# A change to a kernel

A Trainium2 kernel in raw Bass. Each change is traced through the code before it is run; then its result is given, and at the end why.

## The inputs

The reference program's inputs, by name, type and shape:

~~~text
L0_attn_resid_pre: float32 [8, 512, 256]
L0_attn_Wq: float32 [2048, 256]
L0_attn_Wk: float32 [2048, 256]
L0_attn_Wv: float32 [2048, 256]
L0_attn_Wo: float32 [256, 2048]
L0_ffn_weight: float32 [256, 256]
L0_ffn_scale: float32 [256]
L1_attn_Wq: float32 [256, 256]
L1_attn_Wk: float32 [256, 256]
L1_attn_Wv: float32 [256, 256]
L1_attn_Wo: float32 [256, 256]
L1_attn_rms_w: float32 [256]
L1_ffn_router_weight: float32 [8, 256]
L1_ffn_gate_up_proj: float32 [8, 352, 256]
L1_ffn_down_proj: float32 [8, 256, 176]
L1_ffn_sh_gate_w: float32 [704, 256]
L1_ffn_sh_up_w: float32 [704, 256]
L1_ffn_sh_down_w: float32 [256, 704]
L1_ffn_shared_gate_w: float32 [1, 256]
~~~

## The kernel

This version passes the check below. Parts that the changes do not touch are left out, as marked.

~~~python
from contextlib import ExitStack
import numpy as np
import concourse.bass as bass
from concourse import mybir
F32 = mybir.dt.float32
F32R = mybir.dt.float32r
ALU = mybir.AluOpType
ACT = mybir.ActivationFunctionType
AX = mybir.AxisListType
P = 128
D = 256
KC = D // P
S = 512
T = S // P
H0 = 16
DH = 128
PAIRS = H0 // 2
CLIP = 1024.0
MASKED = 1e30
BIG = 3e38
PASSES = ((1, 0), (0, 1), (0, 0))
HI, LO = 0, 1
class Space:
    def __init__(self, nc, stack, prefix):
        self.nc, self.stack, self.prefix = nc, stack, prefix
    def sb(self, name, shape, dt=F32):
        return self.stack.enter_context(self.nc.sbuf_tensor(self.prefix + name, shape, dt))
    def ps(self, name, shape, dt=F32):
        return self.stack.enter_context(self.nc.psum_tensor(self.prefix + name, shape, dt))
    def sem(self, name):
        return self.stack.enter_context(self.nc.semaphore(self.prefix + name))
def softmax_attention(nc, x_tokens, x_t, w_heads, slopes, y_scratch):
    batches = x_tokens.shape[0] - 1
    with ExitStack() as stack:
        m = Space(nc, stack, "attention_")
        w_qk = m.sb("w_qk", [P, H0 * 2 * 2 * KC * DH], F32R)
        w_v = [m.sb(f"w_v_{x}", [P, KC, H0 * DH], F32R) for x in ("hi", "lo")]
        w_o = [m.sb(f"w_o_{x}", [P, H0 * D], F32R) for x in ("hi", "lo")]
        split_weights(nc, w_heads, w_qk, w_v, w_o)
        attend(nc, m, batches, x_tokens, x_t, slopes, y_scratch, w_qk, w_v, w_o)
def split_weights(nc, w_heads, w_qk, w_v, w_o):
    SLOTS = 4
    QK, V, O = 2 * KC * DH, KC * DH, D
    with ExitStack() as stack:
        m = Space(nc, stack, "attention_split_")
        raw = [m.sb(f"raw_{i}", [P, QK + V + O]) for i in range(SLOTS)]
        loaded = [m.sem(f"raw_loaded_{i}") for i in range(SLOTS)]
        high_done = m.sem("w_high_done")
        low_done = m.sem("w_low_done")
        block = stack.enter_context(nc.Block())
        def parts(h, part):
            yield w_qk[:, (2 * h + part) * QK:(2 * h + part + 1) * QK], 0, QK
            yield w_v[part][:, :, h * DH:(h + 1) * DH], QK, V
            yield w_o[part][:, h * O:(h + 1) * O], QK + V, O
        def piece(i, at, n):
            r = raw[i][:, at:at + n]
            return r.rearrange("p (c n) -> p c n", c=KC) if n == V and at == QK else r
        @block.sync
        def _(sp):
            for h in range(H0):
                if h >= SLOTS:
                    sp.wait_ge(low_done, h - SLOTS + 1)
                sp.dma_start(raw[h % SLOTS][:], w_heads[h]).then_inc(loaded[h % SLOTS], 16)
        @block.scalar
        def _(act):
            for h in range(H0):
                act.wait_ge(loaded[h % SLOTS], 16 * (h // SLOTS + 1))
                for n, (dst, at, size) in enumerate(parts(h, HI)):
                    last = act.activation(dst, piece(h % SLOTS, at, size), ACT.Copy)
                last.then_inc(high_done, 1)
        @block.vector
        def _(dve):
            for h in range(H0):
                dve.wait_ge(high_done, h + 1)
                for (dst, at, size), (high, _, _) in zip(parts(h, LO), parts(h, HI)):
                    last = dve.tensor_tensor(dst, piece(h % SLOTS, at, size), high.bitcast(F32), ALU.subtract)
                last.then_inc(low_done, 1)
def attend(nc, m, batches, x_tokens, x_t, slopes, y_scratch, w_qk, w_v, w_o):
    QK = 2 * KC * DH
    stage = [m.sb(f"w_stage_{s}", [P, 2, 2, KC, DH], F32R) for s in "ab"]
    xt_raw = m.sb("xt_raw", [P, KC, S])
    xt = [m.sb(f"xt_{x}", [P, KC, S], F32R) for x in ("hi", "lo")]
    y = m.sb("y_tokens", [P, T, D])
    q = [[m.sb(f"q_{s}_{x}", [P, S], F32R) for x in ("hi", "lo")] for s in "ab"]
    k = [[m.sb(f"k_{s}_{x}", [P, S], F32R) for x in ("hi", "lo")] for s in "ab"]
    v = [m.sb(f"v_{x}", [P, T, 2 * DH], F32R) for x in ("hi", "lo")]
    z = [m.sb(f"z_{x}", [P, S], F32R) for x in ("hi", "lo")]
    pt = [m.sb(f"probs_t_{x}", [P, T, S], F32R) for x in ("hi", "lo")]
    WIDTH = [(t + 1) * P for t in range(T)]
    AT = [sum(WIDTH[:t]) for t in range(T)]
    probs = m.sb("probs", [P, sum(WIDTH)])
    distance = m.sb("distance", [P, S])
    bias = [m.sb(f"bias_{s}", [P, S]) for s in "ab"]
    slope = m.sb("slope", [P, H0])
    ident = m.sb("ident", [P, P])
    count = bias[0][:].bitcast(mybir.dt.int32)
    zeros = m.sb("zeros", [P, 2], F32R)
    low = m.sb("lowest", [P, 2 * T])
    total = m.sb("total", [P, 2 * T])
    inverse = m.sb("inverse", [P, 2 * T])
    scores = [m.ps(f"scores_{i}", [P, S]) for i in range(2)]
    turned = [m.ps(f"turned_{i}", [P, S]) for i in range(2)]
    proj = [m.ps(f"proj_{i}", [P, S]) for i in range(2)]
    out = [m.ps(f"out_{i}", [P, 2, D]) for i in range(2)]
    consts = m.sem("consts")
    stage_in = [m.sem(f"stage_{s}_in") for s in "ab"]
    xt_in, x_in = m.sem("xt_in"), m.sem("x_in")
    xt_high, xt_split = m.sem("xt_high"), m.sem("xt_split")
    proj_ready, proj_high, proj_low = m.sem("proj_ready"), m.sem("proj_high"), m.sem("proj_low")
    scores_ready, scores_clipped = m.sem("scores_ready"), m.sem("scores_clipped")
    biased, exp_done, inverse_done = m.sem("biased"), m.sem("exp_done"), m.sem("inverse_done")
    dve_passed, pool_passed = m.sem("dve_passed"), m.sem("pool_passed")
    bias_ready, probs_ready = m.sem("bias_ready"), m.sem("probs_ready")
    turned_ready, turned_high, turned_low = m.sem("turned_ready"), m.sem("turned_high"), m.sem("turned_low")
    out_ready, y_ready, y_stored = m.sem("out_ready"), m.sem("y_ready"), m.sem("y_stored")
    STEP = 8
    Q_B, K_B, V_0, V_1, Z_A, Q_A, K_A, Z_B = range(STEP)
    AHEAD = 2
    FREE = 2
    HEAD_UNIT = STEP // 2
    block = m.stack.enter_context(nc.Block())
    def numbers(eng, b, i):
        return eng.snap(b * (PAIRS * STEP) + i * STEP)
    @block.sync
    def _(sp):
        def weights(head):
            return w_qk[:, bass.ds(head * (2 * QK), 2 * QK)]
        def load_stage(slot, src):
            dst = stage[slot][:].rearrange("p a b c d -> p (a b c d)")
            sp.dma_start(dst.bitcast(F32), src.bitcast(F32)).then_inc(stage_in[slot], 16)
        def tokens(dram):
            return dram.rearrange("(t p) d -> p t d", p=P)
        sp.dma_start(xt_raw[:], x_t[0]).then_inc(xt_in, 16)
        load_stage(0, weights(0))
        load_stage(1, weights(1))
        sp.dma_start(slope[:], slopes).then_inc(consts, 16)
        sp.dma_start(y[:], tokens(x_tokens[0])).then_inc(x_in, 16)
        def step(n, next_a, next_b):
            sp.wait_ge(proj_ready, n + 2)
            load_stage(0, weights(next_a))
            sp.wait_ge(proj_ready, n + AHEAD + K_B + 1)
            load_stage(1, weights(next_b))
        with sp.Fori(0, batches) as b:
            sp.wait_ge(xt_split, b + 1)
            sp.dma_start(xt_raw[:], x_t[b + 1]).then_inc(xt_in, 16)
            with sp.Fori(0, PAIRS - 1) as i:
                step(numbers(sp, b, i), 2 * i + 2, 2 * i + 3)
            step(numbers(sp, b, PAIRS - 1), 0, 1)
            sp.wait_ge(y_ready, b + 1)
            sp.dma_start(tokens(y_scratch[b]), y[:]).then_inc(y_stored, 16)
            sp.wait_ge(y_stored, 16 * b + 16)
            sp.dma_start(y[:], tokens(x_tokens[b + 1])).then_inc(x_in, 16)
        sp.wait_ge(xt_in, 16 * (batches + 1))
        sp.wait_ge(x_in, 16 * (batches + 1))
        for s in range(2):
            sp.wait_ge(stage_in[s], 16 * (batches * PAIRS + 1))
    @block.gpsimd
    def _(pool):
        pool.memset(ident[:], 0.0).then_inc(consts, 1)
        pool.memset(zeros[:].bitcast(F32), 0.0).then_inc(consts, 1)
        pool.iota(count[:], pattern=[[-1, S]], base=S - P, channel_multiplier=0).then_inc(consts, 1)
        pool.wait_ge(consts, 16 + 3)
        pool.affine_select(ident[:], ident[:], compare_op=ALU.not_equal, fill=1.0, base=0,
                           pattern=[[-1, P]], channel_multiplier=1).then_inc(consts, 1)
        pool.tensor_copy(distance[:], count[:]).then_inc(consts, 1)
        pool.wait_ge(consts, 16 + 5)
        pool.affine_select(distance[:], distance[:], compare_op=ALU.is_ge, fill=MASKED, base=S - P,
                           pattern=[[-1, S]], channel_multiplier=1).then_inc(consts, 1)
        pool.wait_ge(consts, 16 + 6)
        def head_bias(slot, head):
            s = slope[:, bass.ds(head, 1)].broadcast_to([P, S])
            pool.tensor_tensor(bias[slot][:], distance[:], s, ALU.mult).then_inc(bias_ready, HEAD_UNIT)
        def normalise(tile, slot):
            for t in range(T):
                pool.wait_ge(inverse_done, tile + t + 1)
                pool.sem_inc(pool_passed, 1)
                p = probs[:, AT[t]:AT[t] + WIDTH[t]]
                pool.tensor_scalar(p, p, inverse[:, slot * T + t:slot * T + t + 1], 1.0,
                                   ALU.mult, ALU.mult).then_inc(probs_ready, 1)
        head_bias(0, 0)
        head_bias(1, 1)
        normalise(0, 0)
        def step(n, next_a, next_b):
            pool.wait_ge(biased, n + T)
            head_bias(0, next_a)
            normalise(n + T, 1)
            pool.wait_ge(biased, n + 2 * T)
            head_bias(1, next_b)
            normalise(n + 2 * T, 0)
        with pool.Fori(0, batches) as b:
            with pool.Fori(0, PAIRS - 1) as i:
                step(numbers(pool, b, i), 2 * i + 2, 2 * i + 3)
            step(numbers(pool, b, PAIRS - 1), 0, 1)
    @block.tensor
    def _(pe):
        def projection(unit, slot, which):
            for n, (a, b) in enumerate((p, c) for c in range(KC) for p in PASSES):
                last = pe.matmul(proj[unit % 2][:], stage[slot][:, a[0], which, b], xt[a[1]][:, b],
                                 start=(n == 0), stop=(n == 3 * KC - 1))
            last.then_inc(proj_ready, 1)
        def values(half, col):
            for t in range(2):
                at = (2 * half + t) * P
                for n, (a, c) in enumerate((p, c) for c in range(KC) for p in PASSES):
                    last = pe.matmul(proj[half][:, t * 2 * DH:(t + 1) * 2 * DH], xt[a[0]][:, c, at:at + P],
                                     w_v[a[1]][:, c, bass.ds(col, 2 * DH)],
                                     start=(n == 0), stop=(n == 3 * KC - 1))
            last.then_inc(proj_ready, 1)
        def score_tile(slot, t):
            for n, a in enumerate(PASSES):
                last = pe.matmul(scores[t % 2][:, 0:WIDTH[t]], q[slot][a[0]][:, t * P:(t + 1) * P],
                                 k[slot][a[1]][:, 0:WIDTH[t]], start=(n == 0), stop=(n == 2))
            last.then_inc(scores_ready, 1)
        def turn(tile, tiles=range(T)):
            for t in tiles:
                pe.wait_ge(probs_ready, tile + t + 1)
                pe.wait_ge(turned_low, tile + t - 1 + FREE)
                for c in range(t + 1):
                    last = pe.transpose(turned[t % 2][:, c * P:(c + 1) * P],
                                        probs[:, AT[t] + c * P:AT[t] + (c + 1) * P], ident[:])
                last.then_inc(turned_ready, 1)
        def attended(unit, slot):
            for c in range(T):
                for n, a in enumerate(PASSES):
                    last = pe.matmul(proj[unit % 2][:, c * P:S], v[a[0]][:, c, slot * DH:(slot + 1) * DH],
                                     pt[a[1]][:, c, c * P:S], start=(c == 0 and n == 0),
                                     stop=(c == T - 1 and n == 2))
            last.then_inc(proj_ready, 1)
        def project_out(col, tiles=range(T)):
            for t in tiles:
                for a in PASSES:
                    last = pe.matmul(out[t // 2][:, t % 2], z[a[0]][:, t * P:(t + 1) * P],
                                     w_o[a[1]][:, bass.ds(col, D)], start=False, stop=False,
                                     skip_group_check=True)
            return last
        def clear_out():
            for bank in out:
                pe.matmul(bank[:, 0, 0:2], w_qk[:, 0:P], zeros[:], start=True, stop=True,
                          skip_group_check=True)
        def free_bank(n, unit):
            pe.wait_ge(proj_low, n + AHEAD + unit - 1)
        pe.wait_ge(consts, 16 + 6)
        pe.wait_ge(xt_split, 1)
        pe.wait_ge(stage_in[0], 16)
        projection(0, 0, 0)
        projection(1, 0, 1)
        clear_out()
        pe.wait_ge(proj_low, 2)
        for t in range(T):
            if t >= 2:
                pe.wait_ge(scores_clipped, t - 1)
            score_tile(0, t)
        def step(b, n, i, last_pair):
            def scores_of(slot, tile, tiles):
                for t in tiles:
                    pe.wait_ge(scores_clipped, tile + t - 1)
                    score_tile(slot, t)
            pe.wait_ge(stage_in[1], 2 * n + 16)
            for unit, which in ((Q_B, 0), (K_B, 1)):
                free_bank(n, unit)
                projection(unit, 1, which)
            free_bank(n, V_0)
            values(0, i * (2 * DH))
            turn(n)
            free_bank(n, V_1)
            values(1, i * (2 * DH))
            pe.wait_ge(proj_low, n + AHEAD + K_B + 1)
            scores_of(1, n + T, (0, 1))
            free_bank(n, Z_A)
            pe.wait_ge(proj_low, n + AHEAD + V_1 + 1)
            pe.wait_ge(turned_low, n + T + FREE)
            attended(Z_A, 0)
            scores_of(1, n + T, (2, 3))
            pe.wait_ge(stage_in[0], 2 * n + 32)
            if last_pair:
                pe.wait_ge(xt_split, b + 2)
            for unit, which in ((Q_A, 0), (K_A, 1)):
                free_bank(n, unit)
                projection(unit, 0, which)
            turn(n + T, (0, 1))
            pe.wait_ge(proj_low, n + AHEAD + Z_A + 1)
            project_out(i * (2 * D), (0, 1))
            turn(n + T, (2, 3))
            project_out(i * (2 * D), (2, 3))
            pe.wait_ge(proj_low, n + AHEAD + K_A + 1)
            scores_of(0, n + 2 * T, (0, 1))
            free_bank(n, Z_B)
            pe.wait_ge(turned_low, n + 2 * T + FREE)
            attended(Z_B, 1)
            scores_of(0, n + 2 * T, (2, 3))
            pe.wait_ge(proj_low, n + AHEAD + Z_B + 1)
            last = project_out(i * (2 * D) + D)
            if last_pair:
                last.then_inc(out_ready, 1)
        with pe.Fori(0, batches) as b:
            with pe.Fori(0, PAIRS - 1) as i:
                step(b, numbers(pe, b, i), i, False)
            step(b, numbers(pe, b, PAIRS - 1), PAIRS - 1, True)
            pe.wait_ge(y_ready, b + 1)
            clear_out()
    NEGATIVE_SCALE = -1.0 / DH ** 0.5
    def unit_target(number, unit):
        bank = proj[number % 2][:]
        if unit in (V_0, V_1):
            t = 2 * (unit - V_0)
            return bank.rearrange("p (t n) -> p t n", t=2), [x[:, t:t + 2] for x in v], 1.0
        if unit in (Q_A, Q_B):
            return bank, [x[:] for x in q[unit == Q_B]], NEGATIVE_SCALE
        if unit in (K_A, K_B):
            return bank, [x[:] for x in k[unit == K_B]], 1.0
        return bank, [x[:] for x in z], 1.0
    @block.scalar
    def _(act):
        def split_x(b):
            act.wait_ge(xt_in, 16 * b + 16)
            act.activation(xt[HI][:], xt_raw[:], ACT.Copy).then_inc(xt_high, 1)
        def unit_high(number, unit, before=0):
            bank, dst, scale = unit_target(number, unit)
            act.wait_ge(proj_ready, before + number + 1)
            act.activation(dst[HI], bank, ACT.Copy, scale=scale).then_inc(proj_high, 1)
        def exponentials(tile, slot, t):
            act.wait_ge(biased, tile + t + 1)
            p = probs[:, AT[t]:AT[t] + WIDTH[t]]
            c = slot * T + t
            act.activation(p, p, ACT.Exp, bias=low[:, c:c + 1], scale=-1.0,
                           accum_out=total[:, c:c + 1]).then_inc(exp_done, 1)
        def turned_to_high(tile):
            for t in range(T):
                act.wait_ge(turned_ready, tile + t + 1)
                act.activation(pt[HI][:, 0:t + 1, t * P:(t + 1) * P],
                               turned[t % 2][:, 0:WIDTH[t]].rearrange("p (c n) -> p c n", c=t + 1),
                               ACT.Copy).then_inc(turned_high, 1)
        split_x(0)
        for number, unit in enumerate((Q_A, K_A)):
            unit_high(number, unit)
        for t in range(T):
            exponentials(0, 0, t)
        def step(b, n, last_pair):
            unit_high(AHEAD + Q_B, Q_B, n)
            unit_high(AHEAD + K_B, K_B, n)
            unit_high(AHEAD + V_0, V_0, n)
            turned_to_high(n)
            unit_high(AHEAD + V_1, V_1, n)
            if last_pair:
                split_x(b + 1)
            exponentials(n + T, 1, 0)
            exponentials(n + T, 1, 1)
            unit_high(AHEAD + Z_A, Z_A, n)
            exponentials(n + T, 1, 2)
            unit_high(AHEAD + Q_A, Q_A, n)
            exponentials(n + T, 1, 3)
            unit_high(AHEAD + K_A, K_A, n)
            turned_to_high(n + T)
            exponentials(n + 2 * T, 0, 0)
            exponentials(n + 2 * T, 0, 1)
            unit_high(AHEAD + Z_B, Z_B, n)
            exponentials(n + 2 * T, 0, 2)
            exponentials(n + 2 * T, 0, 3)
        with act.Fori(0, batches) as b:
            with act.Fori(0, PAIRS - 1) as i:
                step(b, numbers(act, b, i), False)
            step(b, numbers(act, b, PAIRS - 1), True)
    @block.vector
    def _(dve):
        def split_x(b):
            dve.wait_ge(xt_high, b + 1)
            dve.tensor_tensor(xt[LO][:], xt_raw[:], xt[HI][:].bitcast(F32), ALU.subtract).then_inc(xt_split, 1)
        def unit_low(number, unit, before=0):
            bank, dst, scale = unit_target(number, unit)
            dve.wait_ge(proj_high, before + number + 1)
            high = dst[HI].bitcast(F32)
            if scale == 1.0:
                dve.tensor_tensor(dst[LO], bank, high, ALU.subtract).then_inc(proj_low, 1)
            else:
                dve.scalar_tensor_tensor(dst[LO], bank, scale, high, ALU.mult, ALU.subtract).then_inc(proj_low, 1)
        def clip(tile, t, first=False):
            dve.wait_ge(scores_ready, tile + t + 1)
            if not first:
                dve.wait_ge(turned_ready, tile + t - T + 1)
            dve.tensor_scalar(probs[:, AT[t]:AT[t] + WIDTH[t]], scores[t % 2][:, 0:WIDTH[t]], CLIP, -CLIP,
                              ALU.min, ALU.max).then_inc(scores_clipped, 1)
        def add_bias(tile, slot, t, biases):
            if t == 0:
                dve.wait_ge(bias_ready, biases)
            dve.wait_ge(scores_clipped, tile + t + 1)
            dve.sem_inc(dve_passed, 1)
            p = probs[:, AT[t]:AT[t] + WIDTH[t]]
            c = slot * T + t
            dve.tensor_tensor_reduce(p, p, bias[slot][:, S - WIDTH[t]:S], 1.0, BIG, ALU.add, ALU.min,
                                     low[:, c:c + 1]).then_inc(biased, 1)
        def invert(tile, slot, t):
            dve.wait_ge(exp_done, tile + t + 1)
            c = slot * T + t
            dve.reciprocal(inverse[:, c:c + 1], total[:, c:c + 1]).then_inc(inverse_done, 1)
        def turned_to_low(tile):
            for t in range(T):
                dve.wait_ge(turned_high, tile + t + 1)
                dst = [x[:, 0:t + 1, t * P:(t + 1) * P] for x in pt]
                dve.tensor_tensor(dst[LO], turned[t % 2][:, 0:WIDTH[t]].rearrange("p (c n) -> p c n", c=t + 1),
                                  dst[HI].bitcast(F32), ALU.subtract).then_inc(turned_low, 1)
        def softmax(tile, slot, biases, between, first=False):
            clip(tile, 0, first)
            clip(tile, 1, first)
            add_bias(tile, slot, 0, biases)
            add_bias(tile, slot, 1, biases)
            invert(tile, slot, 0)
            invert(tile, slot, 1)
            between[0]()
            clip(tile, 2, first)
            clip(tile, 3, first)
            add_bias(tile, slot, 2, biases)
            add_bias(tile, slot, 3, biases)
            invert(tile, slot, 2)
            between[1]()
            invert(tile, slot, 3)
            between[2]()
        def nothing():
            pass
        dve.engine_nop().then_inc(turned_low, FREE)
        split_x(0)
        for number, unit in enumerate((Q_A, K_A)):
            unit_low(number, unit)
        softmax(0, 0, HEAD_UNIT, (nothing, nothing, nothing), first=True)
        def step(b, n, last_pair):
            unit_low(AHEAD + Q_B, Q_B, n)
            unit_low(AHEAD + K_B, K_B, n)
            unit_low(AHEAD + V_0, V_0, n)
            turned_to_low(n)
            unit_low(AHEAD + V_1, V_1, n)
            if last_pair:
                split_x(b + 1)
            softmax(n + T, 1, n + 2 * HEAD_UNIT, (lambda: unit_low(AHEAD + Z_A, Z_A, n),
                                                  lambda: unit_low(AHEAD + Q_A, Q_A, n),
                                                  lambda: unit_low(AHEAD + K_A, K_A, n)))
            turned_to_low(n + T)
            softmax(n + 2 * T, 0, n + 3 * HEAD_UNIT, (lambda: unit_low(AHEAD + Z_B, Z_B, n), nothing, nothing))
        with dve.Fori(0, batches) as b:
            with dve.Fori(0, PAIRS - 1) as i:
                step(b, numbers(dve, b, i), False)
            step(b, numbers(dve, b, PAIRS - 1), True)
            dve.wait_ge(x_in, 16 * b + 16)
            dve.wait_ge(out_ready, b + 1)
            for half in range(2):
                part = y[:, 2 * half:2 * half + 2]
                last = dve.tensor_tensor(part, out[half][:], part, ALU.add)
            last.then_inc(y_ready, 1)
H1 = 16
E1 = D // H1
PAD = 32
BLOCKS = H1 * PAD // P
PER_BLOCK = H1 // BLOCKS
LN_EPS, RMS_EPS, NORM_EPS = 1e-5, 1e-5, 1e-7
MAX_NORM = 0.99
EXPERTS = 8
I_MOE, I_SHARED = 176, 704
ROWS = P // EXPERTS
E_CHUNKS = I_MOE // ROWS
S_CHUNKS = -(-I_SHARED // P)
CHUNKS = E_CHUNKS + S_CHUNKS
SHARED = [c % 3 == 2 or c == CHUNKS - 1 for c in range(CHUNKS)]
assert sum(SHARED) == S_CHUNKS
ROUTER = 10
GU = 2 * KC * P
def block_one(nc, y_scratch, weights, tables, result):
    with ExitStack() as stack:
        m = Space(nc, stack, "block_one_")
        resident = dict(
            gate_up=[m.sb(f"gate_up_{x}", [P, CHUNKS, 2, KC, P], F32R) for x in ("hi", "lo")],
            down=[m.sb(f"down_{x}", [P, CHUNKS, D], F32R) for x in ("hi", "lo")],
            qkv=[m.sb(f"qkv_{x}", [P, KC, 3 * D], F32R) for x in ("hi", "lo")],
            router=[m.sb(f"router_{x}", [P, KC, ROUTER], F32R) for x in ("hi", "lo")],
        )
        split_block_one(nc, weights, resident)
        block_one_layers(nc, m, y_scratch, weights, tables, resident, result)
def split_block_one(nc, weights, resident):
    SLOTS = 4
    pieces = []
    for c in range(CHUNKS):
        pieces.append((weights["gate_up"][c], *[x[:, c] for x in resident["gate_up"]]))
        pieces.append((weights["down"][c], *[x[:, c] for x in resident["down"]]))
    for c in range(KC):
        pieces.append((weights["qkv"][:, c], *[x[:, c] for x in resident["qkv"]]))
    pieces.append((weights["router"], *[x[:] for x in resident["router"]]))
    with ExitStack() as stack:
        m = Space(nc, stack, "block_one_split_")
        raw = [m.sb(f"raw_{i}", [P, 3 * D]) for i in range(SLOTS)]
        loaded = [m.sem(f"raw_loaded_{i}") for i in range(SLOTS)]
        high_done, low_done = m.sem("w_high_done"), m.sem("w_low_done")
        block = stack.enter_context(nc.Block())
        def flat(ap):
            names = "abcd"[:len(ap.shape) - 1]
            return ap if len(names) == 1 else ap.rearrange(f"p {' '.join(names)} -> p ({' '.join(names)})")
        @block.sync
        def _(sp):
            for n, (src, high, _) in enumerate(pieces):
                if n >= SLOTS:
                    sp.wait_ge(low_done, n - SLOTS + 1)
                src, size = flat(src), flat(high).shape[1]
                sp.dma_start(raw[n % SLOTS][:, 0:size], src).then_inc(loaded[n % SLOTS], 16)
        @block.scalar
        def _(act):
            for n, (_, high, _) in enumerate(pieces):
                high = flat(high)
                act.wait_ge(loaded[n % SLOTS], 16 * (n // SLOTS + 1))
                act.activation(high, raw[n % SLOTS][:, 0:high.shape[1]], ACT.Copy).then_inc(high_done, 1)
        @block.vector
        def _(dve):
            for n, (_, high, low) in enumerate(pieces):
                high, low = flat(high), flat(low)
                dve.wait_ge(high_done, n + 1)
                dve.tensor_tensor(low, raw[n % SLOTS][:, 0:high.shape[1]], high.bitcast(F32),
                                  ALU.subtract).then_inc(low_done, 1)
def block_one_layers(nc, m, y_scratch, weights, tables, resident, result):
    batches = result.shape[0]
    gate_up, down, qkv, router = (resident[x] for x in ("gate_up", "down", "qkv", "router"))
    ffn_w = m.sb("ffn_w", [P, KC, D])
    ffn_scale = m.sb("ffn_scale", [P, D])
    wo = m.sb("wo", [P, KC, D])
    rms_w = m.sb("rms_w", [P, KC])
    cos, sin = m.sb("cos", [P, T, E1]), m.sb("sin", [P, T, E1])
    decay = m.sb("decay", [P, PER_BLOCK, BLOCKS * P])
    q_decay, k_decay = m.sb("q_decay", [P, H1]), m.sb("k_decay", [P, H1])
    own_head = m.sb("own_head", [P, PER_BLOCK * E1])
    chunk_decay = m.sb("chunk_decay", [P, BLOCKS, PER_BLOCK * E1])
    spread = m.sb("spread", [P, 2, P])
    ident = m.sb("ident", [P, P])
    descending = m.sb("descending", [P, T, EXPERTS])
    power = m.sb("power", [P, 2, T])
    x1 = m.sb("x1", [P, T, D])
    x2 = m.sb("x2", [P, T, D])
    x3 = m.sb("x3", [P, T, D])
    masked = m.sb("masked_scores", [P, PER_BLOCK, BLOCKS * P])
    x1t = masked[:, 0:KC]
    total = masked[:, KC:].rearrange("p a (b d) -> p (a b) d", d=D)
    x2_squares = total
    x2t = [m.sb(f"x2t_{x}", [P, KC, S], F32R) for x in ("hi", "lo")]
    x3t = [m.sb(f"x3t_{x}", [P, KC, S], F32R) for x in ("hi", "lo")]
    qk = m.sb("qk", [P, 2 * H1, E1])
    swapped = m.sb("swapped", [P, 2 * H1, E1])
    qk_pad = m.sb("qk_pad", [P, 2 * H1, PAD])
    kd_pad = m.sb("kd_pad", [P, H1, PAD])
    v = m.sb("v", [P, D])
    qt, kt = m.sb("qt", [P, BLOCKS * P]), m.sb("kt", [P, BLOCKS * P])
    state = m.sb("state", [P, BLOCKS, PER_BLOCK * E1])
    faded = m.sb("faded", [P, BLOCKS, PER_BLOCK * E1])
    update = m.sb("update", [P, BLOCKS, PER_BLOCK * E1])
    attn = m.sb("attn", [P, D])
    attn_t = m.sb("attn_t", [P, KC, P])
    junk = m.sb("junk", [P, D])
    stats, moments = m.sb("stats", [P, T, 6]), m.sb("moments", [P, T, 2])
    variance, inverse = m.sb("variance", [P, T]), m.sb("inverse", [P, T])
    squares = m.sb("squares", [P, T])
    norm = m.sb("norm", [P, 8, T])
    attn_squares, attn_inverse = m.sb("attn_squares", [P, T]), m.sb("attn_inverse", [P, T])
    logits = m.sb("logits", [P, T, ROUTER])
    pick = m.sb("pick", [P, 5, T, EXPERTS])
    best = m.sb("best", [P, 8, T])
    mix = m.sb("mix", [P, T, EXPERTS + 1])
    mix_t = m.sb("mix_t", [EXPERTS + 1, S])
    share = [m.sb(f"share_{x}", [P, S]) for x in ("experts", "shared")]
    SLOTS = 2
    hidden = [m.sb(f"hidden_{i}", [P, S]) for i in range(SLOTS)]
    hidden_split = [[m.sb(f"hidden_{x}_{i}", [P, S], F32R) for x in ("hi", "lo")] for i in range(SLOTS)]
    BANKS = 4
    bank = [m.ps(f"bank_{i}", [P, 512]) for i in range(BANKS)]
    gate_bank, up_bank = m.ps("gate_bank", [P, S]), m.ps("up_bank", [P, S])
    out = [m.ps(f"out_{i}", [P, 2, D]) for i in range(2)]
    loaded, consts = m.sem("loaded"), m.sem("consts")
    bank_ready = [m.sem(f"bank_{i}_ready") for i in range(BANKS)]
    bank_taken = [m.sem(f"bank_{i}_taken") for i in range(BANKS)]
    gate_ready, gate_taken = m.sem("gate_ready"), m.sem("gate_taken")
    up_ready, up_taken = m.sem("up_ready"), m.sem("up_taken")
    y_in, result_out = m.sem("y_in"), m.sem("result_out")
    stats_done, inverse_done = m.sem("stats_done"), m.sem("inverse_done")
    x1_done, x2_done, x3_done = m.sem("x1_done"), m.sem("x2_done"), m.sem("x3_done")
    turned_x1 = m.sem("turned_x1")
    x2t_high, x2t_split, x3t_high, x3t_split = (m.sem(x) for x in ("x2t_high", "x2t_split", "x3t_high", "x3t_split"))
    scaled, squares_done, norms_done, norm_floored, tanh_done = (
        m.sem(x) for x in ("scaled", "squares_done", "norms_done", "norm_floored", "tanh_done"))
    qk_copied, v_copied, swapped_done, rotated, kd_done = (
        m.sem(x) for x in ("qk_copied", "v_copied", "swapped_done", "rotated", "kd_done"))
    qt_done, kt_done, masked_done = m.sem("qt_done"), m.sem("kt_done"), m.sem("masked_done")
    state_ready, state_faded, update_done = m.sem("state_ready"), m.sem("state_faded"), m.sem("update_done")
    attn_done, attn_squared, attn_inverse_done, attn_t_done = (
        m.sem(x) for x in ("attn_done", "attn_squared", "attn_inverse_done", "attn_t_done"))
    gap_done, exp_done, mix_done, mix_t_done, share_done = (
        m.sem(x) for x in ("gap_done", "exp_done", "mix_done", "mix_t_done", "share_done"))
    tanh_gate, product_done, weighted, hidden_high, hidden_low = (
        m.sem(x) for x in ("tanh_gate", "product_done", "weighted", "hidden_high", "hidden_low"))
    x3_kept = m.sem("x3_kept")
    down_done, moe_done, result_ready = m.sem("down_done"), m.sem("moe_done"), m.sem("result_ready")
    front_chain, back_chain = m.sem("front_chain"), m.sem("back_chain")
    pool_chain, final_chain = m.sem("pool_chain"), m.sem("final_chain")
    final_stats, final_inverse = m.sem("final_stats"), m.sem("final_inverse")
    dve_passed, pool_passed = m.sem("dve_passed"), m.sem("pool_passed")
    X1T, FFN, X2T = 0, 2, 4
    TILE = 6
    QK_, V_, QT, KT, SCORES, MIXED, UPDATE, ATTN_T, OUT = 0, 1, 2, 3, 4, 8, 9, 10, 11
    PER_TILE = 12
    X3T = TILE + T * PER_TILE
    USES = X3T + KC
    PER_BANK = USES // BANKS
    RESULT_FREE = 17
    assert USES % BANKS == 0
    def at(t, use):
        return TILE + t * PER_TILE + use
    def bank_of(use):
        return bank[use % BANKS]
    def wait_bank(eng, b, use):
        eng.wait_ge(bank_ready[use % BANKS], b * PER_BANK + (use // BANKS + 1))
    def wait_free(eng, b, use):
        eng.wait_ge(bank_taken[use % BANKS], b * PER_BANK + (use // BANKS + 1))
    GATE_LOGITS, GATE_SHARE, UP_MIX, UP_SHARE = 0, 2, 1, 2
    MOE_USES = CHUNKS + 2
    def gate_use(c):
        return c + 2 if c else 1
    def up_use(c):
        return c + 2 if c else 0
    AHEAD_OF = [1, 6, 2, 8] + T * [0, 2, 2, 1, 2, 1]
    ROUTING_STEPS = 5
    EXPERT_STEPS = ROUTING_STEPS + 3 * (CHUNKS - 1) + 1
    def interleave(layers, experts):
        for n in AHEAD_OF:
            for _ in range(n):
                next(experts)
            next(layers)
        for _ in range(EXPERT_STEPS - 1 - sum(AHEAD_OF)):
            next(experts)
        for part in (layers, experts):
            for _ in part:
                pass
    def alone(part):
        for _ in part:
            pass
# ... lines 635 to 640 left out
    LOADED = 16 * len(loads)
# ... lines 642 to 644 left out
        def tokens(dram):
            return dram.rearrange("(t p) d -> p t d", p=P)
# ... lines 647 to 649 left out
        def store(b):
            sp.wait_ge(result_ready, b + 1)
            sp.dma_start(tokens(result[b]), total[:]).then_inc(result_out, 16)
# ... lines 653 to 659 left out
    def _(pool):
# ... lines 661 to 664 left out
        def root(dst, src, which):
            return pool.tensor_tensor(dst, src, power[:, which, 0:dst.shape[1]], ALU.pow)
        def layer_inverse(stats_sem, count, chain, chain_value, signal):
            pool.wait_ge(stats_sem, count)
            pool.sem_inc(pool_passed, 1)
            pool.tensor_scalar(variance[:], moments[:, :, 1], LN_EPS, 1.0, ALU.add, ALU.mult)\
                .then_inc(chain, 1)
            pool.wait_ge(chain, chain_value)
            root(inverse[:], variance[:], 0).then_inc(signal, 1)
        CHAIN = 3 + T
        def layers(b):
# ... lines 676 to 683 left out
            for t in range(T):
# ... lines 685 to 707 left out
                if t < T - 1:
                    pool.tensor_tensor(state[:], faded[:], update[:], ALU.add).then_inc(state_ready, 1)
                else:
                    pool.sem_inc(pool_passed, 1)
                    pool.memset(state[:], 0.0).then_inc(state_ready, 1)
# ... lines 713 to 716 left out
        def experts(b):
            for _ in range(ROUTING_STEPS - 1):
                yield
            pool.wait_ge(share_done, 2 * b + 2)
            weight(b, 0)
            yield
            for c in range(1, CHUNKS):
                yield
                weight(b, c)
                yield
                yield
            layer_inverse(final_stats, b + 1, final_chain, b + 1, final_inverse)
        def weight(b, c):
            pool.wait_ge(product_done, CHUNKS * b + c + 1)
            h = hidden[c % SLOTS][:]
            pool.tensor_tensor(h, h, share[SHARED[c]][:], ALU.mult).then_inc(weighted, 1)
# ... lines 733 to 737 left out
    def _(pe):
        def transposes(b, use, src, col):
            wait_free(pe, b, use)
            for t in range(T):
                last = pe.transpose(bank_of(use)[:, t * P:(t + 1) * P], src[:, t, col:col + P], ident[:])
            last.then_inc(bank_ready[use % BANKS], 1)
        def layers(b):
# ... lines 745 to 764 left out
            for t in range(T):
# ... lines 766 to 805 left out
                W = PER_BLOCK * E1
# ... lines 807 to 835 left out
        def experts(b):
            def free(taken, use):
                pe.wait_ge(taken, MOE_USES * b + use + 1)
            def expand(c, which, target, use, taken, ready):
                free(taken, use)
                for n, (p, k) in enumerate((p, k) for k in range(KC) for p in PASSES):
                    last = pe.matmul(target[:], gate_up[p[0]][:, c, which, k], x3t[p[1]][:, k],
                                     start=(n == 0), stop=(n == 3 * KC - 1))
                last.then_inc(ready, 1)
            def gate(c):
                expand(c, 0, gate_bank, gate_use(c), gate_taken, gate_ready)
            def up(c):
                expand(c, 1, up_bank, up_use(c), up_taken, up_ready)
            def contract(c):
                pe.wait_ge(hidden_low, CHUNKS * b + c + 1)
                for t in range(T):
                    for n, p in enumerate(PASSES):
                        last = pe.matmul(out[t // 2][:, t % 2], hidden_split[c % SLOTS][p[0]][:, t * P:(t + 1) * P],
                                         down[p[1]][:, c], start=(c == 0 and n == 0 and t % 2 == 0),
                                         stop=(c == CHUNKS - 1 and n == 2), skip_group_check=True)
                last.then_inc(down_done, 1)
            pe.wait_ge(x3t_split, 2 * b + 2)
# ... lines 858 to 941 left out
            def tanh(c):
                act.wait_ge(gate_ready, MOE_USES * b + gate_use(c) + 1)
                act.activation(hidden[c % SLOTS][:], gate_bank[:], ACT.Tanh, scale=0.5).then_inc(tanh_gate, 1)
            def high(c):
                act.wait_ge(weighted, CHUNKS * b + c + 1)
                act.activation(hidden_split[c % SLOTS][HI][:], hidden[c % SLOTS][:], ACT.Copy)\
                    .then_inc(hidden_high, 1)
# ... lines 949 to 976 left out
    def _(dve):
# ... lines 978 to 984 left out
        FRONT_LINKS, BACK_LINKS = 30, 58
        class Chain:
            def __init__(self, sem, base, links):
                self.sem, self.base, self.n, self.links = sem, base, 0, links
            def link(self, instruction):
                instruction.then_inc(self.sem, 1)
                self.n += 1
                dve.wait_ge(self.sem, self.base + self.n)
            def close(self):
                assert self.n == self.links, self.n
        def statistics(chain, src, signal):
            for t in range(T):
                last = dve.bn_stats(stats[:, t], src[:, t])
            chain.link(last)
            dve.sem_inc(dve_passed, 1)
            for t in range(T):
                last = dve.bn_aggr(moments[:, t], stats[:, t])
            last.then_inc(signal, 1)
        def normalise(src, dst, signal):
            for t in range(T):
                last = dve.tensor_scalar(dst[:, t], src[:, t], moments[:, t, 0:1], inverse[:, t:t + 1],
                                         ALU.subtract, ALU.mult)
            last.then_inc(signal, 1)
# ... lines 1008 to 1127 left out
            def wide(x):
                return x[:, :, None].broadcast_to([P, T, EXPERTS])
# ... lines 1130 to 1151 left out
            def activated(c):
                h = hidden[c % SLOTS][:]
                dve.wait_ge(tanh_gate, CHUNKS * b + c + 1)
                link(dve.scalar_tensor_tensor(h, h, 1.0, gate_bank[:], ALU.add, ALU.mult))
                dve.sem_inc(gate_taken, 1)
            def product(c):
                h = hidden[c % SLOTS][:]
                dve.wait_ge(up_ready, MOE_USES * b + up_use(c) + 1)
                link(dve.tensor_tensor(h, up_bank[:], h, ALU.mult))
                dve.sem_inc(up_taken, 1)
                dve.sem_inc(product_done, 1)
            def low(c):
                dve.wait_ge(hidden_high, CHUNKS * b + c + 1)
                dve.tensor_tensor(hidden_split[c % SLOTS][LO][:], hidden[c % SLOTS][:],
                                  hidden_split[c % SLOTS][HI][:].bitcast(F32), ALU.subtract).then_inc(hidden_low, 1)
# ... lines 1167 to 1206 left out
def two_block_kernel(nc, x_tokens, x_t, w_heads, slopes, *rest):
    result = rest[-1]
    weights = dict(zip(WEIGHTS, rest))
    tables = dict(zip(TABLES, rest[len(WEIGHTS):]))
    batches = result.shape[0]
    y_scratch = nc.dram_tensor("y_scratch", (batches, S, D), F32, kind="Internal").ap()
    softmax_attention(nc, x_tokens, x_t, w_heads, slopes, y_scratch)
    block_one(nc, y_scratch, weights, tables, result)
WEIGHTS = ("gate_up", "down", "qkv", "router", "ffn_w", "ffn_scale", "wo", "rms_w")
TABLES = ("cos", "sin", "decay", "q_decay", "k_decay", "own_head", "chunk_decay", "spread", "ident",
          "descending", "power")
def alibi_slopes(heads):
    return [2.0 ** (-8.0 * (h + 1) / heads) for h in range(heads)]
def shape_tables():
# ... lines 1221 to 1227 left out
    sin = np.concatenate([np.sin(theta), -np.sin(theta)], axis=1)
    def tiles(a):
        return a.reshape(T, P, -1).transpose(1, 0, 2)
    i = np.arange(P, dtype=f32)
# ... lines 1232 to 1242 left out
    tables = dict(
        cos=tiles(cos), sin=tiles(sin), decay=decay,
        q_decay=r[None, :] ** (i[:, None] + 1), k_decay=r[None, :] ** (P - 1 - i[:, None]),
        own_head=own, chunk_decay=own[:, None, :] * np.repeat(block_r, E1, axis=1)[None],
# ... lines 1247 to 1250 left out
def by_row(a):
    return a.reshape(KC, P, -1).transpose(1, 0, 2)
def pack_attention(Wq, Wk, Wv, Wo):
    qkv = [w.reshape(H0, DH, KC, P).transpose(0, 3, 2, 1).reshape(H0, P, KC * DH) for w in (Wq, Wk, Wv)]
    return np.concatenate(qkv + [Wo.reshape(D, H0, DH).transpose(1, 2, 0)], axis=2)
def pack_experts(gate_up_proj, down_proj, sh_gate_w, sh_up_w, sh_down_w):
    def chunks(experts, shared):
        n = shared.shape[1]
        e = experts.reshape(EXPERTS, E_CHUNKS, ROWS, n).transpose(1, 0, 2, 3).reshape(E_CHUNKS, P, n)
        s = np.zeros((S_CHUNKS * P, n), shared.dtype)
        s[:I_SHARED] = shared
        s = iter(s.reshape(S_CHUNKS, P, n))
        e = iter(e)
        return np.stack([next(s if x else e) for x in SHARED])
    gate = chunks(gate_up_proj[:, :I_MOE], sh_gate_w)
    up = chunks(gate_up_proj[:, I_MOE:], sh_up_w)
    both = np.stack([gate, up], axis=1).reshape(CHUNKS, 2, P, KC, P)
    return both.transpose(0, 4, 1, 3, 2), chunks(down_proj.transpose(0, 2, 1), sh_down_w.T)
def kernel(**inputs):
# ... lines 1270 to 1295 left out
    args = [nc.dram_tensor(n, v.shape, F32, kind="ExternalInput").ap() for n, v in arrays.items()]
    result = nc.dram_tensor("out_result", (batches, S, D), F32, kind="ExternalOutput").ap()
# ... lines 1298 to 1301 left out
~~~

## The check

Each version is built for the chip and then run in the instruction-level simulator with its race detector on. The run must end, and the outputs must be finite and agree with the reference within bounds. A version can fail by a data race, a semaphore race, a deadlock, NaN or inf, wrong values, a read of memory that it has not written, or a refusal by the build. The simulator fills memory that was never written with NaN and refuses most reads of bytes that still belong to an earlier tile. The race detector takes semaphore waits and drains, with what follows from them, as order. Queue order serves between TensorE's matmuls and transposes, except in the row-tile case below; on another engine it does not order a compute instruction's write after an earlier compute instruction's read, whatever the distance. It also counts as data races, when nothing orders them, two engines on one PSUM bank and 32-partition quadrant, reads included; two matmuls from different row tiles of one tiling mode into one bank and quadrant; and two Pool instructions in which different Q7 cores both read or both write the same 16 partitions, the cores being counted from each operand's start partition. A wait on an engine's compute instruction covers its earlier compute instructions. Most reads of SBUF or PSUM bytes last written under another tensor's name are refused, padding included.

## Change 1, to the kernel above

~~~diff
--- before.py
+++ after.py
@@ -219,8 +219,10 @@
                     last = pe.transpose(turned[t % 2][:, c * P:(c + 1) * P],
                                         probs[:, AT[t] + c * P:AT[t] + (c + 1) * P], ident[:])
                 last.then_inc(turned_ready, 1)
-        def attended(unit, slot):
+        def attended(unit, slot, n):
             for c in range(T):
+                if unit == Z_A and c % 2 == 0:
+                    pe.wait_ge(proj_low, n + AHEAD + (V_0 if c == 0 else V_1) + 1)
                 for n, a in enumerate(PASSES):
                     last = pe.matmul(proj[unit % 2][:, c * P:S], v[a[0]][:, c, slot * DH:(slot + 1) * DH],
                                      pt[a[1]][:, c, c * P:S], start=(c == 0 and n == 0),
@@ -250,6 +252,7 @@
             if t >= 2:
                 pe.wait_ge(scores_clipped, t - 1)
             score_tile(0, t)
+        turn(0, (0, 1))
         def step(b, n, i, last_pair):
             def scores_of(slot, tile, tiles):
                 for t in tiles:
@@ -259,25 +262,25 @@
             for unit, which in ((Q_B, 0), (K_B, 1)):
                 free_bank(n, unit)
                 projection(unit, 1, which)
+            turn(n, (2,))
             free_bank(n, V_0)
             values(0, i * (2 * DH))
-            turn(n)
+            turn(n, (3,))
             free_bank(n, V_1)
             values(1, i * (2 * DH))
             pe.wait_ge(proj_low, n + AHEAD + K_B + 1)
             scores_of(1, n + T, (0, 1))
             free_bank(n, Z_A)
-            pe.wait_ge(proj_low, n + AHEAD + V_1 + 1)
             pe.wait_ge(turned_low, n + T + FREE)
-            attended(Z_A, 0)
+            attended(Z_A, 0, n)
             scores_of(1, n + T, (2, 3))
+            turn(n + T, (0, 1))
             pe.wait_ge(stage_in[0], 2 * n + 32)
             if last_pair:
                 pe.wait_ge(xt_split, b + 2)
             for unit, which in ((Q_A, 0), (K_A, 1)):
                 free_bank(n, unit)
                 projection(unit, 0, which)
-            turn(n + T, (0, 1))
             pe.wait_ge(proj_low, n + AHEAD + Z_A + 1)
             project_out(i * (2 * D), (0, 1))
             turn(n + T, (2, 3))
@@ -286,8 +289,9 @@
             scores_of(0, n + 2 * T, (0, 1))
             free_bank(n, Z_B)
             pe.wait_ge(turned_low, n + 2 * T + FREE)
-            attended(Z_B, 1)
+            attended(Z_B, 1, n)
             scores_of(0, n + 2 * T, (2, 3))
+            turn(n + 2 * T, (0, 1))
             pe.wait_ge(proj_low, n + AHEAD + Z_B + 1)
             last = project_out(i * (2 * D) + D)
             if last_pair:
@@ -324,8 +328,8 @@
             c = slot * T + t
             act.activation(p, p, ACT.Exp, bias=low[:, c:c + 1], scale=-1.0,
                            accum_out=total[:, c:c + 1]).then_inc(exp_done, 1)
-        def turned_to_high(tile):
-            for t in range(T):
+        def turned_to_high(tile, tiles):
+            for t in tiles:
                 act.wait_ge(turned_ready, tile + t + 1)
                 act.activation(pt[HI][:, 0:t + 1, t * P:(t + 1) * P],
                                turned[t % 2][:, 0:WIDTH[t]].rearrange("p (c n) -> p c n", c=t + 1),
@@ -335,25 +339,29 @@
             unit_high(number, unit)
         for t in range(T):
             exponentials(0, 0, t)
+        turned_to_high(0, (0, 1))
         def step(b, n, last_pair):
             unit_high(AHEAD + Q_B, Q_B, n)
             unit_high(AHEAD + K_B, K_B, n)
+            turned_to_high(n, (2,))
             unit_high(AHEAD + V_0, V_0, n)
-            turned_to_high(n)
+            turned_to_high(n, (3,))
             unit_high(AHEAD + V_1, V_1, n)
             if last_pair:
                 split_x(b + 1)
             exponentials(n + T, 1, 0)
             exponentials(n + T, 1, 1)
             unit_high(AHEAD + Z_A, Z_A, n)
+            turned_to_high(n + T, (0, 1))
             exponentials(n + T, 1, 2)
             unit_high(AHEAD + Q_A, Q_A, n)
             exponentials(n + T, 1, 3)
             unit_high(AHEAD + K_A, K_A, n)
-            turned_to_high(n + T)
+            turned_to_high(n + T, (2, 3))
             exponentials(n + 2 * T, 0, 0)
             exponentials(n + 2 * T, 0, 1)
             unit_high(AHEAD + Z_B, Z_B, n)
+            turned_to_high(n + 2 * T, (0, 1))
             exponentials(n + 2 * T, 0, 2)
             exponentials(n + 2 * T, 0, 3)
         with act.Fori(0, batches) as b:
@@ -392,8 +400,8 @@
             dve.wait_ge(exp_done, tile + t + 1)
             c = slot * T + t
             dve.reciprocal(inverse[:, c:c + 1], total[:, c:c + 1]).then_inc(inverse_done, 1)
-        def turned_to_low(tile):
-            for t in range(T):
+        def turned_to_low(tile, tiles):
+            for t in tiles:
                 dve.wait_ge(turned_high, tile + t + 1)
                 dst = [x[:, 0:t + 1, t * P:(t + 1) * P] for x in pt]
                 dve.tensor_tensor(dst[LO], turned[t % 2][:, 0:WIDTH[t]].rearrange("p (c n) -> p c n", c=t + 1),
@@ -408,6 +416,7 @@
             between[0]()
             clip(tile, 2, first)
             clip(tile, 3, first)
+            turned_to_low(tile, (0, 1))
             add_bias(tile, slot, 2, biases)
             add_bias(tile, slot, 3, biases)
             invert(tile, slot, 2)
@@ -424,15 +433,16 @@
         def step(b, n, last_pair):
             unit_low(AHEAD + Q_B, Q_B, n)
             unit_low(AHEAD + K_B, K_B, n)
+            turned_to_low(n, (2,))
             unit_low(AHEAD + V_0, V_0, n)
-            turned_to_low(n)
+            turned_to_low(n, (3,))
             unit_low(AHEAD + V_1, V_1, n)
             if last_pair:
                 split_x(b + 1)
             softmax(n + T, 1, n + 2 * HEAD_UNIT, (lambda: unit_low(AHEAD + Z_A, Z_A, n),
                                                   lambda: unit_low(AHEAD + Q_A, Q_A, n),
                                                   lambda: unit_low(AHEAD + K_A, K_A, n)))
-            turned_to_low(n + T)
+            turned_to_low(n + T, (2, 3))
             softmax(n + 2 * T, 0, n + 3 * HEAD_UNIT, (lambda: unit_low(AHEAD + Z_B, Z_B, n), nothing, nothing))
         with dve.Fori(0, batches) as b:
             with dve.Fori(0, PAIRS - 1) as i:
~~~

### Trace

1. Hunks in order.
 - `attended(unit, slot, n)`: new parameter. For `Z_A`, waits on `proj_low` at c = 0 and c = 2. Touches `proj[0]`, `v`, `pt`.
 - PE prologue: adds `turn(0, (0, 1))`. Touches `probs` tiles 0 and 1, banks `turned[0]` and `turned[1]`, `turned_ready`.
 - PE step: `turn(n)` becomes `turn(n, (2,))` before `values(0)` and `turn(n, (3,))` after it. The `V_1` wait moves into `attended`. `turn(n + T, (0, 1))` moves ahead of Q_A. `turn(n + 2 * T, (0, 1))` is added after the last scores.
 - ACT: `turned_to_high(tile, tiles)`. The prologue gains `turned_to_high(0, (0, 1))` after the four exponentials; the step calls are split. Touches `pt[HI]` and `turned_high`.
 - DVE: `turned_to_low(tile, tiles)`. A call for `(0, 1)` is added inside `softmax` between `clip(tile, 3)` and `add_bias(tile, slot, 2)`; the step calls are split. Touches `pt[LO]` and `turned_low`.

2. Waits in `attended`. Removed: `pe.wait_ge(proj_low, n + AHEAD + V_1 + 1)`, that is n + 6. Added: c = 0 waits for n + 5 (V_0), c = 2 for n + 6 (V_1). `v[..][:, c]` for c = 0, 1 is filled by V_0 and for c = 2, 3 by V_1, from `t = 2 * (unit - V_0)`. Each chunk is read after the low half of its unit, and DVE posts that low half only after the high half through `proj_high`. The bank `proj[0]` for Z_A is last read by V_0's low half, and `free_bank(n, Z_A)` waits for n + 5. Each chunk of `v` is therefore covered by its own wait.

3. `turned` bank reuse. For global tile g = tile + t the wait is `turned_low >= g + 1`, and the counter starts at 2 from `dve.engine_nop().then_inc(turned_low, FREE)`. At g = 0 and 1 the targets are 1 and 2, both met at the start. At g = 2 the target is 3, so one tile's low half must be done, namely g = 0 on bank 0. At g = 4 the target is 5, so g = 2 must be done, again bank 0. Both readers of a bank precede its next writer, because the low half waits on `turned_high`.

4. `pt` reuse in the loop. Does ACT write `pt[HI]` for tile n + T while `attended(Z_A)` still reads tile n's transposes? ACT runs `unit_high(AHEAD + Z_A, Z_A, n)` first, and that waits on the `proj_ready` carried by the last matmul of `attended`. A wait on that matmul covers the earlier ones. On DVE, `between[0]()` holds `unit_low(AHEAD + Z_A, ...)`, ahead of the new `turned_to_low`. The n + 2T call has the same guard through Z_B on both engines. Inside the loop the new early writes come after the old reads.

5. Engine order of a loop trip, n = 0, first half.
 - ACT: exponentials 4 and 5 (tiles counted globally), high of Z_A, `turned_to_high(4, (0, 1))`, exponential 6, high of Q_A, exponential 7.
 - DVE: clips 4, 5; biases 4, 5; inverts 4, 5; low of Z_A; clips 6, 7; `turned_to_low(4, (0, 1))`; bias 6; bias 7.
 - PE: scores 4, 5; `attended(Z_A)`; scores 6, 7; `turn(4, (0, 1))`; Q_A.

 Does DVE's wait for `turned_high >= 5` close? ACT reaches that conversion after exponential 5 and Z_A only. Neither needs bias 6. PE's `turn(4, (0, 1))` needs `probs_ready >= 5` and 6, which come from Pool after inverts 4 and 5, both already issued on DVE. Scores 6 and 7 need clips 4 and 5. The chain goes forward only.

6. Second half of a trip. ACT runs exponentials 8 and 9, high of Z_B, `turned_to_high(8, (0, 1))`, then exponential 10. DVE has clips 10, 11, then `turned_to_low(8, (0, 1))`, then bias 10. ACT's conversion stands before the exponential that needs bias 10, so the placement agrees with DVE again. `turn(8, (0, 1))` on PE follows scores 10 and 11.

7. Prologue: the order of the same pieces differs there, so it is traced apart. DVE calls `softmax(0, 0, HEAD_UNIT, (nothing, nothing, nothing), first=True)`, and the inserted `turned_to_low(tile, (0, 1))` has no condition on `first`. DVE order: clips 0, 1; biases 0, 1 (`biased` = 2); inverts 0, 1; clips 2, 3; then `dve.wait_ge(turned_high, 0 + 0 + 1)`; only afterwards biases 2 and 3.

 ACT order in its prologue is:
 `for t in range(T): exponentials(0, 0, t)` followed by `turned_to_high(0, (0, 1))`.
 Trip t = 0 waits for `biased >= 1`, t = 1 for 2, t = 2 for 3, t = 3 for 4.

8. Question: who can raise `biased` from 2 to 3, or `turned_high` from 0 to 1? `biased` is raised only by `tensor_tensor_reduce` in `add_bias`, and its third call sits behind DVE's wait on `turned_high`. `turned_high` is raised only in `turned_to_high`, whose first call sits behind ACT's wait for `biased >= 3`. No other printed line raises either; the nop adds to `turned_low` alone. Each queue is a strict FIFO per the Trainium skill's PSUM page, so neither engine can step past its wait.

9. What do the others do meanwhile? PE scores 2 and 3 wait for `scores_clipped` 1 and 2, given by clips 0 and 1, so clips 2 and 3 do complete. Pool normalises tiles 0 and 1 (`probs_ready` = 2) after `inverse_done` 1 and 2, then waits for 3. PE runs `turn(0, (0, 1))`, projects Q_B and K_B (free on `proj_low` 1 and 2), then stops at `turn(0, (2,))` on `probs_ready >= 3`. SP waits on `y_ready` or an earlier `proj_ready`. Nothing independent can break the cycle between ACT and DVE.

10. Could a race be met before the stop? The new early accesses are the transposes of probs tiles 0 and 1, held by `probs_ready` 1 and 2. They write banks that nobody has used, with `ident` covered by the `consts` wait. Q_B's projection into `proj[0]` follows Q_A's low half, and K_B into `proj[1]` follows K_A's. Clips 2 and 3 write `probs` columns distinct from tiles 0 and 1, and their `scores` banks are re-written only after clips 0 and 1. Every increment of the touched semaphores comes from one engine, apart from `consts`, which the diff leaves alone. No race appears ahead of the stop.

11. Weighing. Operands keep their engines, dtypes and shapes, so no build rule is newly met; the left-out lines of block one are untouched. The loop is consistent, but the prologue on ACT kept its four exponentials together while DVE now converts before biases 2 and 3. ACT at `biased >= 3` and DVE at `turned_high >= 1` wait on each other on every schedule, before the first trip. The forecast is a deadlock.

Verdict before the run: it deadlocks (chance of passing: 2 in 100).

### Result

The version deadlocked.

~~~text
DeadlockException: Deadlock detected!
simulate(): machine quiescent with 13 timeline(s) still parked — deadlock:
  Core 0: DVE waits for ACT, ACT waits for DVE.
  The program has branches, so an instruction said to be still to come may never run.
  Core 0: DVE is stuck at I-1207 (TensorTensor, kernel.py:407): attention_turned_high (Sem126) is 0 and must be >= 1. ACT I-1009 (Activation, kernel.py:334) would add 1, but comes 2 instructions after I-1005, where ACT is stuck; 17 more instructions would add to it.
  Core 0: ACT is stuck at I-1005 (Activation, kernel.py:329): attention_biased (Sem118) is 2 and must be >= 3. DVE I-6086 (ISA, kernel.py:397) would add 1, but comes 4 instructions after I-1207, where DVE is stuck; 17 more instructions would add to it.
  Core 0: PE is st
~~~

## Trying a fix

Steps 7 and 8 found it. DVE I-1207 is the prologue's `turned_to_low`, waiting for `attention_turned_high` 1; ACT I-1005 is `exponentials(0, 0, 2)`, holding `attention_biased` at 2 against 3. The change's ACT prologue call stands too late; it belongs between exponentials 1 and 2.

~~~diff
--- before.py
+++ after.py
@@ -338,7 +338,9 @@
         for number, unit in enumerate((Q_A, K_A)):
             unit_high(number, unit)
-        for t in range(T):
+        for t in (0, 1):
             exponentials(0, 0, t)
         turned_to_high(0, (0, 1))
+        for t in (2, 3):
+            exponentials(0, 0, t)
         def step(b, n, last_pair):
             unit_high(AHEAD + Q_B, Q_B, n)
~~~

ACT now needs only `biased` 2 before converting tiles 0 and 1. Their transposes need inverts 0 and 1 and clips 0 and 1, all ahead of DVE's wait, so `turned_high` rises and biases 2 and 3 follow. Semaphore totals are unchanged and the first writes to `pt` have no earlier reader. The remaining risk is a loop fault that the prologue stop hid; the bank, `pt` and `v` waits recount cleanly, so a pass is likely. Chance of passing: 94 in 100.

The patched version deadlocked.

~~~text
DeadlockException: Deadlock detected!
simulate(): machine quiescent with 35 timeline(s) still parked — deadlock:
  core 0 I-1055: parked on SemWait { wait: SyncWait { sync_type: semaphore, id: 113, ant_name: Some("attention_proj_ready"), wait_mode: sem_ge_reg, wait_value: None, wait_reg: Some("Activation_tmp_1052") }, receive_overhead_ns: 8 }
  core 0 I-1057: parked on DeviceAcquire { device: Engine { engine: Activation, component: WAIT_STAGE }, role: OTHER, parts: DeviceParts { mask: 65535, mode: 0 } }
  core 0 I-1059: parked on DeviceAcquire { device: Engine { engine: Activation, component: WAIT_STAGE }, role: OTHER, parts: DeviceParts { mask: 65535, mode: 0 } }
  core 0 I-1061: parked on DeviceAcquire { device: Engine { engine: Activation, component: WAIT_STAGE }, role: OTHER, parts: DeviceParts { mask: 65535, mode: 0 } }
[cut]
~~~

### A second try, on top of the first

The first fault is gone: ACT now parks on `attention_proj_ready` at I-1055, with a register target that only its loop uses. Another fault, hidden before, shows. The change gave `attended` a parameter `n`, but `for n, a in enumerate(PASSES)` rebinds it. After c = 0 and 1, `n` is 2, so the wait at c = 2 is 2 + 2 + 3 + 1 = 8 instead of n + 6. In trip n = 0, `proj_low` 8 is Q_A's low half, whose projection PE issues only after `attended(Z_A)`. PE stops, Z_A never raises `proj_ready` to 7, and ACT's high of Z_A waits, likely I-1055; I-1057, I-1059 and I-1061 park at its wait stage. In later trips 8 would be too weak. The parameter needs a name the inner loop leaves alone. No other printed helper rebinds a count it still needs.

~~~diff
--- before.py
+++ after.py
@@ -220,8 +220,8 @@
                                         probs[:, AT[t] + c * P:AT[t] + (c + 1) * P], ident[:])
                 last.then_inc(turned_ready, 1)
-        def attended(unit, slot, n):
+        def attended(unit, slot, base):
             for c in range(T):
                 if unit == Z_A and c % 2 == 0:
-                    pe.wait_ge(proj_low, n + AHEAD + (V_0 if c == 0 else V_1) + 1)
+                    pe.wait_ge(proj_low, base + AHEAD + (V_0 if c == 0 else V_1) + 1)
                 for n, a in enumerate(PASSES):
                     last = pe.matmul(proj[unit % 2][:, c * P:S], v[a[0]][:, c, slot * DH:(slot + 1) * DH],
~~~

At c = 2 the wait becomes n + 6 on each trip, reached by V_1's low half, which DVE issues before it needs Z_A. PE can finish Z_A, and `v` chunks 2 and 3 are covered in later trips too. The calls pass `n` by position, so they still fit. No count or space changes. The remaining risk is a race or wait past this stop; the `turned`, `probs` and `pt` orders recount without a gap. Chance of passing: 95 in 100.

The patched version passed the check.

The second run confirms that the prologue cycle was gone, and the pass confirms the two repairs together; the patched version was not run on a chip. The patch cures both faults. It gives up no part of the change: ACT's exponentials 2 and 3 follow the conversion, but DVE's order already put it ahead of biases 2 and 3. The first try's "the bank, `pt` and `v` waits recount cleanly" is false: the `v` wait at c = 2 was 8, not n + 6.

## Why change 1 failed

Two rules decide the case. First, each engine takes its waits in program order, so two engines stop when each awaited increment stands behind the other's wait. That follows from the code and the first message. Before the change, DVE's `softmax` held no wait on `turned_high`, so ACT's four prologue exponentials could stay together.

Second, a Python loop variable rebinds a parameter of the same name, and a wait's target is built from the value that the name has at that line. This follows from the printed helper and the second run. Before the change, the V_1 wait stood in `step`, where `n` was still the trip's base, and `attended` needed no base.

The Trainium skill's PSUM page states that the ScalarE and VectorE queues are strict FIFO, so a chip would hang likewise in the prologue.

The trace in hindsight. The forecast of a deadlock was right, by the reported cause: steps 7 and 8 decided it. Step 2 is false at "c = 2 for n + 6 (V_1)": the inner loop rebinds `n`, so the target is 8 on every trip, and "Each chunk is read after the low half of its unit" and "Each chunk of `v` is therefore covered by its own wait" fail as well. Step 5's "The chain goes forward only" is false for the same reason, and step 11's "The loop is consistent" falls with them. The second run met this fault once the prologue could finish; the patched version has neither fault. No deciding step rested on left-out lines.

To carry over. When a shared helper such as `softmax` gains a cross-engine wait, trace the prologue's calls as well as the loop's on both engines. When a helper gains a parameter used in a wait, check that no inner loop variable rebinds its name before a use, with a use in a later trip of the outer loop counted.
